# A change to a kernel

A Trainium2 kernel in raw Bass. Each change is traced through the code before it is run; then its result is given, and at the end why.

## The inputs

From the reference program:

~~~python
kernel_name = 'mk_decoder_postln_d1_seqx_r8_1b9ce9'
~~~

The reference program's inputs, by name, type and shape:

~~~text
x: float32 [32, 64, 512]
ctx_4096: float32 [32, 64, 512]
mask_BxSxS2_ff1: float32 [32, 64, 64]
L0_attn_Wq: float32 [512, 512]
L0_attn_bq: float32 [512]
L0_attn_Wk: float32 [512, 512]
L0_attn_bk: float32 [512]
L0_attn_Wv: float32 [512, 512]
L0_attn_bv: float32 [512]
L0_attn_Wo: float32 [512, 512]
L0_attn_bo: float32 [512]
L0_xattn_wq: float32 [512, 4096]
L0_xattn_wk: float32 [512, 1024]
L0_xattn_wv: float32 [512, 1024]
L0_xattn_wo: float32 [4096, 512]
L0_ffn_gate_w: float32 [16, 512]
L0_ffn_bias: float32 [16]
L0_ffn_Wg: float32 [16, 256, 512]
L0_ffn_Wu: float32 [16, 256, 512]
L0_ffn_Wd: float32 [16, 512, 256]
L0_ffn_Sg: float32 [256, 512]
L0_ffn_Su: float32 [256, 512]
L0_ffn_Sd: float32 [512, 256]
~~~

## The kernel

This version passes the check below. Parts that the changes do not touch are left out, as marked.

~~~python
import concourse.bass as bass
from concourse import mybir
from contextlib import ExitStack
F32, F16, U32 = mybir.dt.float32, mybir.dt.float16, mybir.dt.uint32
ALU, ACT, AX = mybir.AluOpType, mybir.ActivationFunctionType, mybir.AxisListType
B, S, D = 32, 64, 512
T = B * S
P = 128
NT = T // P
TQ = 4
NQ = NT // TQ
QT = TQ * P
KD = D // P
H1, HD1 = 32, 16
HG = P // HD1
H2, HKV, HD2 = 32, 8, 128
GQ = H2 // HKV
NE, TOPK, FI = 16, 4, 256
IB = FI // P
# ... lines 20 to 26 left out
WS = 64.0
OS = 64.0
# ... lines 29 to 31 left out
    def __init__(self, sem, body, rounds, post=(), steps=NQ):
        self.sem, self.body, self.rounds, self.post, self.steps = sem, list(body), rounds, list(post), steps
        self.index = {k: n for n, k in enumerate(self.body)}
# ... lines 35 to 39 left out
    def mark(self, instruction, name, step):
        order = self.post if step.i is None else self.body
        key = name if step.i is None else (step.q, name)
        assert order[self.cursor] == key, (order[self.cursor], key)
        self.cursor = (self.cursor + 1) % len(order)
        instruction.then_inc(self.sem, 1)
    def value(self, name, step, back=0):
        n = len(self.body)
        if step.i is None:
            if back == 0:
                return (self.rounds + 1) * n + self.post_index[name] + 1
            return self.rounds * n + self.index[(self.steps - back, name)] + 1
        q = step.q - back
        if q >= 0:
            return step.i * n + n + self.index[(q, name)] + 1
        return step.i * n + self.index[(q + self.steps, name)] + 1
class Step:
    def __init__(self, i, q):
        self.i, self.q = i, q
def events(per_step, extra=(), steps=NQ):
    out = []
    for q in range(steps):
        for name in per_step:
            out.append((q, name))
            for qq, after, names in extra:
                if qq == q and after == name:
                    out += [(q, x) for x in names]
    return out
def build(nc, x, xT, cT, maskf, wqT, bq, wkT, bk, wvT, bv, woT, bo, xwq, xwk, xwv, xwo,
# ... lines 69 to 71 left out
    with top:
        def sb(name, shape, dt=F32, where=top):
            return where.enter_context(nc.sbuf_tensor(name, shape, dt))
        def sem(name):
            return top.enter_context(nc.semaphore(name))
        bank = [top.enter_context(nc.psum_tensor(f"bank{n}", [P, 512], F32)) for n in range(8)]
# ... lines 78 to 94 left out
        def split_on_pool(pool, chain, raw, hi, lo, scale=None):
# ... lines 96 to 197 left out
        def self_attention(prefetch_ctx):
            NG, FW = H1 // HG, 3 * P
            with ExitStack() as ctx:
# ... lines 201 to 204 left out
                raw_o, wo_h, wo_l = raw_out[:, 0:D], out_h[:, 0:D], out_l[:, 0:D]
# ... lines 206 to 211 left out
                mx, sm, rs = b("mx", [P, 4, 8]), b("sm", [P, 4, 8]), b("rs", [P, TQ, HG, 1])
                vf, vh, vl = b("vf", [P, TQ, P]), b("vh", [P, TQ, P], F16), b("vl", [P, TQ, P], F16)
# ... lines 214 to 217 left out
                s_rf, s_ro, s_cn = sem("sa_s_rf"), sem("sa_s_ro"), sem("sa_s_cn")
                s_st, s_q0h, s_q0l, s_xq, s_acc = (sem("sa_" + n) for n in ("s_st0", "s_q0h", "s_q0l", "s_xq", "s_acc"))
                SB, PTB, PVB = [bank[2], bank[3]], [bank[4], bank[5]], bank[6]
                uses = ["k", "q", "v", "oT", "w0", "w1", "w2", "w3"]
# ... lines 222 to 233 left out
                freed = {"k": (AC, "kf"), "q": (DV, "ql"), "oT": (DV, "ol"), "v": (DV, "vf"),
# ... lines 235 to 237 left out
                def gbank(pe, name, st):
                    n = uses.index(name)
                    prev = uses[n - 2]
                    tl, ev = freed[prev]
                    back = 1 if n < 2 or (st.i is None and prev in ("k", "q", "v")) else 0
                    pe.wait_ge(tl.sem, tl.value(ev, st, back))
                    return bank[n % 2]
                def pair_values(copy, out, v, done):
                    for e in range(2):
                        for b2 in range(2):
                            rows, src = slice(64 * e, 64 * e + 64), slice(64 * b2, 64 * b2 + 64)
# ... lines 249 to 252 left out
                def _(sp):
# ... lines 254 to 266 left out
                    sp.dma_start(raw_o, woT[0:P, :]).then_inc(s_ro, 16)
                    sp.wait_ge(s_pre_v, 3)
                    with sp.Fori(0, NG) as i:
                        nxt = (i + 1) % NG
                        front_weights(nxt)
                        sp.wait_ge(DV.sem, DV.value("wol", Step(i, 0)))
                        met(sp)
                        sp.dma_start(raw_o, woT[bass.ds(nxt * P, P), :]).then_inc(s_ro, 16)
                        sp.wait_ge(DV.sem, DV.value("bc1", Step(i, 3)))
                        met(sp)
                    sp.wait_ge(s_ro, 16 * (NG + 1))
                def split_front_hi(act):
                    return act.activation(flat_f[1], flat_f[0], ACT.Copy, scale=WS)
                def split_front_lo(dve):
                    return dve.scalar_tensor_tensor(flat_f[2], flat_f[0], WS, flat_f[1], ALU.mult, ALU.subtract)
                @block.gpsimd
                def _(pool):
# ... lines 284 to 292 left out
                    def load(n):
                        src = views[n // NQ][0].rearrange("(k p) t -> p k t", p=P)
                        q = n % NQ
                        pool.dma_start(stage[n % 2][:, :, :], src[:, :, q * QT:(q + 1) * QT]).then_inc(s_stage[n % 2], 16)
# ... lines 297 to 322 left out
                def _(act):
                    act.wait_ge(s_st, 16)
                    act.activation(xh[:, :, 0:QT], stage[0][:, :, :], ACT.Copy).then_inc(s_q0h, 1)
# ... lines 326 to 330 left out
                    def back_p(st, js=J4):
                        for j in js:
                            act.wait_ge(PE.sem, PE.value(f"pt{j}", st))
                            act.wait_ge(PE.sem, PE.value("pv", st, 1))
                            AC.mark(act.activation(pth[:, j, :, :].rearrange("p a b -> p (a b)"), PTB[j % 2][:, :], ACT.Copy),
                                    f"pe{j}", st)
                    def back_o(st):
                        act.wait_ge(PE.sem, PE.value("oT", st))
                        act.wait_ge(PE.sem, PE.value("w3", st, 1))
                        AC.mark(act.activation(oh[:, :], bank[1][:, :], ACT.Copy), "oh", st)
                    def exponentials(st, js):
                        for j in js:
                            act.wait_ge(DV.sem, DV.value(f"sb{j}", st))
                            s2 = sc[:, j, :, :, :].rearrange("p a b c -> p (a b c)")
                            AC.mark(act.activation(s2, s2, ACT.Exp, scale=float(HD1) ** -0.5 / (WS * WS)), f"ex{j}", st)
                    with act.Fori(0, NG) as i:
                        for q in range(NQ):
# ... lines 348 to 367 left out
                            act.wait_ge(AC.sem, AC.value("vh", st))
# ... lines 369 to 374 left out
                            if q == 0:
                                act.wait_ge(s_ro, i * 16 + 16)
                                act.wait_ge(PE.sem, PE.value("w3", st))
# ... lines 378 to 381 left out
                def _(dve):
                    dve.wait_ge(s_q0h, 1)
                    dve.tensor_tensor(xl[:, :, 0:QT], stage[0][:, :, :], xh[:, :, 0:QT], ALU.subtract).then_inc(s_q0l, 1)
                    dve.wait_ge(s_pre_a, 1)
                    split_front_lo(dve).then_inc(s_pre_v, 1)
# ... lines 387 to 395 left out
                    def back_lo(st, j):
                        dve.wait_ge(AC.sem, AC.value(f"pe{j}", st))
                        h2 = pth[:, j, :, :].rearrange("p a b -> p (a b)")
                        DV.mark(dve.tensor_tensor(ptl[:, j, :, :].rearrange("p a b -> p (a b)"), PTB[j % 2][:, :], h2,
                                                  ALU.subtract), f"pl{j}", st)
                    def back_norm(st):
                        dve.wait_ge(PE.sem, PE.value("pv", st))
                        dve.wait_ge(DV.sem, DV.value("rc", st, 1))
# ... lines 404 to 411 left out
                    def back_add(st, tiles):
                        dve.wait_ge(s_acc, 1)
                        for t in tiles:
                            dve.wait_ge(PE.sem, PE.value(f"w{t}", st))
                            row = acc[:, t + TQ * ((st.q - 1) % NQ if st.i is not None else NQ - 1), :]
                            DV.mark(dve.scalar_tensor_tensor(row, bank[t % 2][:, :], 1 / (WS * WS), row, ALU.mult, ALU.add),
                                    f"w{t}", st)
                    def smax(st, j, part):
                        s3 = sc[:, j, :, :, :].rearrange("p a b c -> p (a b) c")
                        if part == "mn":
                            dve.wait_ge(PE.sem, PE.value(f"s{j}", st))
                            DV.mark(dve.tensor_tensor(s3, SB[j % 2][:, :].rearrange("p (a c) -> p a c", a=8),
                                                      caus[:, :].rearrange("p (a c) -> p a c", a=1).to_broadcast([P, 8, S]),
                                                      ALU.min), f"mn{j}", st)
                        elif part == "mx":
                            dve.wait_ge(DV.sem, DV.value(f"mn{j}", st))
                            DV.mark(dve.tensor_reduce(mx[:, j, :], s3, AX.X, ALU.max), f"mx{j}", st)
                        else:
                            dve.wait_ge(DV.sem, DV.value(f"mx{j}", st))
                            DV.mark(dve.tensor_tensor(s3, s3, mx[:, j, :].rearrange("p (a c) -> p a c", c=1)
                                                      .to_broadcast([P, 8, S]), ALU.subtract), f"sb{j}", st)
                    with dve.Fori(0, NG) as i:
                        for q in range(NQ):
# ... lines 435 to 462 left out
                            dve.wait_ge(AC.sem, AC.value("vh", st))
                            DV.mark(dve.tensor_tensor(vl[:, :, :], vf[:, :, :], vh[:, :, :], ALU.subtract), "vl", st)
                            dve.wait_ge(DV.sem, DV.value("vl", st))
                            pair_values(lambda o, v: dve.tensor_copy(o, v), vbl, vl, lambda m: DV.mark(m, "vb", st))
                            if q == 3:
                                dve.wait_ge(AC.sem, AC.value("wfh", st))
# ... lines 469 to 472 left out
                            if q == 0:
                                dve.wait_ge(AC.sem, AC.value("woh", st))
                                DV.mark(dve.scalar_tensor_tensor(wo_l, raw_o, WS, wo_h, ALU.mult, ALU.subtract), "wol", st)
# ... lines 476 to 478 left out
                            dve.wait_ge(DV.sem, DV.value("sum", st))
# ... lines 480 to 488 left out
                def _(pe):
# ... lines 490 to 499 left out
                    def back_p(st, js):
                        for j in js:
                            if j == 0:
                                pe.wait_ge(AC.sem, AC.value("ex3", st, 1))
                            if j < 2:
                                pe.wait_ge(DV.sem, DV.value(f"pl{j + 2}", st, 1))
                            else:
                                pe.wait_ge(DV.sem, DV.value(f"pl{j - 2}", st))
                            for t in range(TQ):
                                mm = pe.transpose(PTB[j % 2][:, t * P:(t + 1) * P],
                                                  sc[:, j, t, :, :].rearrange("p e k -> p (e k)"), ident[:, :])
                            PE.mark(mm, f"pt{j}", st)
                    def back_pv(st, ts=range(TQ)):
# ... lines 513 to 532 left out
                    def back_out(st):
                        pe.wait_ge(DV.sem, DV.value("ol", st))
                        if st.q == 1:
                            pe.wait_ge(DV.sem, DV.value("wol", st, 1))
                        for t in range(TQ):
                            o = gbank(pe, f"w{t}", st)
                            tok = slice(t * P, (t + 1) * P)
                            PE.mark(three_pass(pe, o[:, :], [(oh[:, tok], ol[:, tok], wo_h, wo_l)]), f"w{t}", st)
                    def scores(st, js):
                        for j in js:
                            if j < 2:
                                pe.wait_ge(DV.sem, DV.value(f"mn{j + 2}", st, 1))
                            else:
                                pe.wait_ge(DV.sem, DV.value(f"mn{j - 2}", st))
# ... lines 547 to 553 left out
                    with pe.Fori(0, NG) as i:
                        for q in range(NQ):
                            st = Step(i, q)
                            if q == 0:
                                pe.wait_ge(DV.sem, DV.value("wfl", st, 1))
# ... lines 559 to 583 left out
                    back_p(st, J4)
                    back_pv(st)
                    back_turn(st)
                    back_out(st)
        def cross_attention():
            NG = HKV
            FW = GQ * HD2 + 2 * HD2
            with ExitStack() as ctx:
                def b(name, shape, dt=F32):
                    return sb("xa_" + name, shape, dt, ctx)
                raw_f, wf_h, wf_l = (blocks(z, KD)(FW) for z in (raw_front, front_h, front_l))
                flat_f = [z[:, 0:KD * FW] for z in (raw_front, front_h, front_l)]
                raw_o, wo_h, wo_l = (blocks(z, GQ)(D) for z in (raw_out, out_h, out_l))
                cs, sn = b("cs", [P, S]), b("sn", [P, S])
                NR = 1 + GQ
                x0 = [b(f"x0_{r}", [P, QT]) for r in range(NR)]
                xs = [b(f"xs_{r}", [P, QT]) for r in range(NR)]
                rr = [b(f"rr_{r}", [P, QT]) for r in range(2)]
                rkh, rkl = b("rkh", [P, 2 * TQ, S], F16), b("rkl", [P, 2 * TQ, S], F16)
                rqh, rql = (b(n, [P, GQ // 2, 2 * TQ, 2, S], F16) for n in ("rqh", "rql"))
                sc = b("sc", [P, 2, TQ, 2, S])
                mx, sm, rs = b("mx", [P, 2, 8]), b("sm", [P, 2, 8]), b("rs", [P, 2, 8])
                vh, vl = b("vh", [P, TQ, P], F16), b("vl", [P, TQ, P], F16)
                pth, ptl = b("pth", [P, 2, TQ, P], F16), b("ptl", [P, 2, TQ, P], F16)
                oh, ol = b("oh", [P, GQ, QT], F16), b("ol", [P, GQ, QT], F16)
# ... lines 609 to 650 stand in the diff
                        c = 0
                        for w, n in ((xwq, GQ * HD2), (xwk, HD2), (xwv, HD2)):
                            sp.dma_start(raw_f[:, :, c:c + n],
                                         w.rearrange("(k p) n -> p k n", p=P)[:, :, bass.ds(g * n, n)]).then_inc(s_rf, 16)
                            c += n
                    def out_weights(g):
                        sp.dma_start(raw_o[:, :, :], xwo[bass.ds(g * GQ * HD2, GQ * HD2), :]
                                     .rearrange("(h p) n -> p h n", p=P)).then_inc(s_ro, 16)
                    sp.dma_start(cs[:, :], cosT).then_inc(s_cn, 16)
                    sp.dma_start(sn[:, :], sinT).then_inc(s_cn, 16)
                    out_weights(0)
# ... lines 662 to 668 stand in the diff
                        met(sp)
                    sp.wait_ge(s_ro, 16 * (NG + 1))
                def split_front_hi(act):
                    return act.activation(flat_f[1], flat_f[0], ACT.Copy, scale=WS)
                def split_front_lo(dve):
                    return dve.scalar_tensor_tensor(flat_f[2], flat_f[0], WS, flat_f[1], ALU.mult, ALU.subtract)
                @block.gpsimd
                def _(pool):
                    s_zero = sem("xa_zero")
                    for z in (sc, vh):
                        pool.memset(z[:], 0.0)
                    pool.memset(vl[:], 0.0).then_inc(s_zero, 1)
# ... lines 681 to 683 left out
                    with pool.Fori(0, NG) as i:
                        for q in range(NQ):
                            st = Step(i, q)
                            for r in range(NR):
                                pool.wait_ge(AC.sem, AC.value(f"r{r}", st))
                                xr = xs[r][:, :].rearrange("p (a s) -> p a s", s=S)
                                PO.mark(pool.tensor_tensor(xr, xr, sn[:, :].rearrange("p (a s) -> p a s", a=1)
                                                           .to_broadcast([P, QT // S, S]), ALU.mult), f"sm{r}", st)
                            pool.wait_ge(DV.sem, DV.value("rc", st))
                            s4 = sc[:, :, :, :, :].rearrange("p h t b k -> p (h t b) k")
                            PO.mark(pool.tensor_tensor(s4, s4, rs[:, :, :].rearrange("p h (t a) -> p (h t) a", a=1)
                                                       .to_broadcast([P, 16, S]), ALU.mult), "nm", st)
                @block.scalar
                def _(act):
                    AC.start(act)
                    def back_p(st):
                        for h in range(2):
                            act.wait_ge(PE.sem, PE.value(f"pt{h}", st))
# ... lines 702 to 709 stand in the diff
                            AC.mark(act.activation(heads(oh, tp, b2), PVB[c][:, :].rearrange("p (t h s) -> p t h s", t=2, h=GQ),
                                                   ACT.Copy), f"hi{c}", st)
                    def copies(st, r):
# ... lines 713 to 720 stand in the diff
                        act.wait_ge(DV.sem, DV.value(f"ra{r}", st))
                        if r == 0:
                            act.wait_ge(PE.sem, PE.value("s1", st, 1))
                        AC.mark(act.activation(rotated(rkh, rqh, r), rr[r % 2][:, :].rearrange("p (a s) -> p a s", s=S),
                                               ACT.Copy), f"h{r}", st)
# ... lines 726 to 743 stand in the diff
                            for h in range(2):
# ... lines 745 to 756 stand in the diff
                    DV.start(dve)
                    def back_p_lo(st):
                        for h in range(2):
                            dve.wait_ge(AC.sem, AC.value(f"pe{h}", st))
# ... lines 761 to 768 stand in the diff
                                                      heads(oh, tp, b2), ALU.subtract), f"lo{c}", st)
                    def back_add(st, ts=range(TQ)):
# ... lines 771 to 782 stand in the diff
                        dve.wait_ge(DV.sem, DV.value(f"cm{r}", st))
                        dve.wait_ge(DV.sem, DV.value(f"l{r - 2}", st) if r >= 2 else DV.value(f"l{NR - 1}", st, 1))
                        DV.mark(dve.tensor_tensor(rr[r % 2][:, :], x0[r][:, :], xs[r][:, :], ALU.add), f"ra{r}", st)
                    def rotated_lo(st, r):
                        dve.wait_ge(AC.sem, AC.value(f"h{r}", st))
                        DV.mark(dve.tensor_tensor(rotated(rkl, rql, r), rr[r % 2][:, :].rearrange("p (a s) -> p a s", s=S),
                                                  rotated(rkh, rqh, r), ALU.subtract), f"l{r}", st)
                    def smax(st, h, part):
                        s3 = sc[:, h, :, :, :].rearrange("p a b c -> p (a b) c")
                        if part == "mn":
                            bnd = bound[:, 2 * TQ * st.q:2 * TQ * (st.q + 1), :]
                            dve.wait_ge(PE.sem, PE.value(f"s{h}", st))
                            DV.mark(dve.tensor_tensor(s3, SB[h][:, :].rearrange("p (a c) -> p a c", a=8), bnd, ALU.min),
                                    f"mn{h}", st)
                        elif part == "mx":
                            dve.wait_ge(DV.sem, DV.value(f"mn{h}", st))
                            DV.mark(dve.tensor_reduce(mx[:, h, :], s3, AX.X, ALU.max), f"mx{h}", st)
                        else:
                            dve.wait_ge(DV.sem, DV.value(f"mx{h}", st))
                            DV.mark(dve.tensor_tensor(s3, s3, mx[:, h, :].rearrange("p (a c) -> p a c", c=1)
                                                      .to_broadcast([P, 8, S]), ALU.subtract), f"sb{h}", st)
# ... lines 804 to 850 stand in the diff
                    PE.start(pe)
                    def back_p(st):
                        pe.wait_ge(PO.sem, PO.value("nm", st, 1))
                        for h in range(2):
                            pe.wait_ge(DV.sem, DV.value(f"lo{2 + h}", st, 1))
                            for t in range(TQ):
                                mm = pe.transpose(PTB[h][:, t * P:(t + 1) * P],
                                                  sc[:, h, t, :, :].rearrange("p b k -> p (b k)"), ident[:, :])
                            PE.mark(mm, f"pt{h}", st)
                    def back_pv(st):
                        pe.wait_ge(DV.sem, DV.value("pl1", st))
                        pe.wait_ge(DV.sem, DV.value("vl", st, 1))
                        for c in range(4):
                            tp, b2 = c // 2, c % 2
                            if c < 2:
                                pe.wait_ge(DV.sem, DV.value(f"lo{c}", st, 1))
                            rows = slice(64 * b2, 64 * b2 + 64)
                            for t2 in range(2):
                                t = 2 * tp + t2
# ... lines 870 to 879 stand in the diff
                            tok = slice(t * P, (t + 1) * P)
# ... lines 881 to 887 stand in the diff
                            mm = three_pass(pe, SB[h][:, 64 * bb:64 * bb + 64],
                                            [(rqh[:, h, bb, :, :].rearrange(pair), rql[:, h, bb, :, :].rearrange(pair),
                                              rkh[:, bb, :], rkl[:, bb, :])])
                        PE.mark(mm, f"s{h}", st)
                    with pe.Fori(0, NG) as i:
                        for q in range(NQ):
                            st = Step(i, q)
                            if q == 0:
                                pe.wait_ge(DV.sem, DV.value("wfl", st, 1))
                            tok = slice(q * QT, (q + 1) * QT)
                            for r in range(NR):
                                if r == NR - 1:
                                    back_p(st)
                                o = gbank(pe, f"r{r}", st)
                                c = GQ * HD2 if r == 0 else (r - 1) * HD2
# ... lines 903 to 908 stand in the diff
                                tk = slice(q * QT + t * P, q * QT + (t + 1) * P)
                                mm = three_pass(pe, o[:, t * P:(t + 1) * P],
# ... lines 911 to 920 stand in the diff
                    back_out(st)
        def shared_weights(m):
            s_w, s_c, s_ch = sem("se_w"), sem("se_c"), sem("se_chain")
            def prefetch(sp):
# ... lines 925 to 929 left out
                for dst, src in ((m.count, iota), (m.tile_no, tileno), (m.part_no, partno), (m.limits, limits), (m.spare, spare), (m.ones, ones),
                                 (m.lower, lower)):
                    sp.dma_start(dst[:, :], src).then_inc(s_c, 16)
                sp.wait_ge(s_c, 16 * 10)
            def prepare(pool):
                chain = chained(pool, s_ch)
                pool.wait_ge(s_w, 32)
                for raw, hi, lo, n in ((raw_front, front_h, front_l, KD * 2 * FI), (raw_out, out_h, out_l, IB * D)):
                    split_on_pool(pool, chain, raw[:, 0:n], hi[:, 0:n], lo[:, 0:n], WS)
# ... lines 939 to 941 left out
        def moe_buffers(where):
            def b(name, shape, dt=F32):
                return sb("moe_" + name, shape, dt, where)
# ... lines 945 to 964 left out
        def expert_weights(sp, m, tile, par, s_rf, s_ro, front=True, outer=True):
# ... lines 966 to 969 left out
            if outer:
                sp.dma_start(m.raw_o[par].rearrange("p (k n) -> p k n", k=IB),
                             ed[bass.ds(e * FI, FI), :].rearrange("(k p) n -> p k n", p=P)).then_inc(s_ro, 16)
# ... lines 973 to 988 left out
        def route_and_shared(m):
            with ExitStack() as ctx:
# ... lines 991 to 1003 left out
                slotf, col, row = b("slotf", [P, TOPK, NT]), b("col", [P, TOPK, NT]), b("row", [P, TOPK, NT])
                filled, empty, turn_no = b("filled", [P, COLS]), b("empty", [P, COLS]), b("turn_no", [P, COLS])
                NR = 8
# ... lines 1007 to 1010 left out
                tl = b("tl", [P, TQ, D], F16)
# ... lines 1012 to 1014 left out
                wo_h, wo_l = (blocks(w, IB)(D) for w in (out_h, out_l))
# ... lines 1016 to 1022 left out
                PE = Timeline(sem("ro_pe"), [], 0,
# ... lines 1024 to 1027 left out
                AC = Timeline(sem("ro_act"), [], 0, ["th0", "sig"] + shared_act[0] + ["th1", "th2"] + shared_act[1]
                              + ["part0", "part1", "part2", "part3", "th3", "part4", "part5"] + shared_act[2][:2]
                              + ["part6", "part7"] + shared_act[2][2:] + ["wfh"] + shared_act[3] + ["xh0", "xh1"])
                DV = Timeline(sem("ro_dve"), [], 0,
# ... lines 1032 to 1036 left out
                PO = Timeline(sem("ro_pool"), [], 0, ["tl0"] + quad("zl", 0, IB) + ["tl1", "tl2"] + quad("zl", 1, IB)
# ... lines 1038 to 1042 left out
                def _(sp):
                    for q in range(NQ):
# ... lines 1045 to 1047 left out
                        wait(sp, PO, f"tl{q}")
                        sp.dma_start(rows[:, :, D:2 * D], tl[:, :, :]).then_inc(s_x, 16)
# ... lines 1050 to 1090 left out
                def _(act):
                    def high_tokens(q):
                        if q:
                            act.wait_ge(s_x, 32 * q)
                            wait(act, PO, f"tl{q - 1}")
                        AC.mark(act.activation(th, acc[:, q * TQ:(q + 1) * TQ, :], ACT.Copy), f"th{q}", N0)
                    def part_numbers(*groups):
                        for g in groups:
                            wait(act, DV, f"col{g}")
                            AC.mark(act.activation(part_at[g % 2][:, :, :], at_col[g % 2][:, :, :], ACT.Copy,
                                                   scale=m.part_no[:, 0:1]), f"part{g}", N0)
# ... lines 1102 to 1113 left out
                    AC.mark(act.activation(sg[:, :, :].rearrange("p t e -> p (t e)"), bank[0][:, 0:NT * NE], ACT.Exp,
                                           scale=-1 / WS), "sig", N0)
# ... lines 1116 to 1129 left out
                    for half in range(2):
                        dst, src = turned(m, 0, 0, half)
                        AC.mark(act.activation(dst, src, ACT.Copy), f"xh{half}", N0)
                @block.vector
                def _(dve):
# ... lines 1135 to 1165 left out
                    dve.tensor_scalar(gh[:, :, :], raw[:, :, :], WS, None, ALU.mult).then_inc(s_g, 1)
# ... lines 1167 to 1247 left out
                    wait(dve, AC, "wfh")
# ... lines 1249 to 1252 left out
                    for half in range(2):
                        dst, src = turned(m, 0, 1, half)
# ... lines 1255 to 1257 left out
                def _(pe):
                    def place_picks(*groups):
                        for g in groups:
                            wait(pe, PO, f"tile{g}")
                            wait(pe, AC, f"part{g}")
                            wait(pe, DV, f"row{g}")
# ... lines 1264 to 1280 left out
                    def back(q):
# ... lines 1282 to 1319 left out
        def experts(m):
            NR, U = NTILES // 2, 2
            with ExitStack() as ctx:
# ... lines 1323 to 1330 left out
                s_rf, s_ro, s_rows, s_yo = ([sem(f"mo_{n}{j}") for j in range(2)] for n in ("rf", "ro", "rows", "yo"))
# ... lines 1332 to 1346 left out
                            sp.wait_ge(DV.sem, DV.value("wfl", st, 1))
                            met(sp)
                            expert_weights(sp, m, tile, q, s_rf[q], None, outer=False)
                            sp.wait_ge(DV.sem, DV.value("wol", st))
# ... lines 1351 to 1406 left out
                def _(act):
# ... lines 1408 to 1412 left out
                    with act.Fori(0, NR) as i:
                        for q in range(U):
# ... lines 1415 to 1427 left out
                            for half in range(2):
                                dst, src = turned(m, nx, 0, half)
# ... lines 1430 to 1433 left out
                def _(dve):
# ... lines 1435 to 1439 left out
                    with dve.Fori(0, NR) as i:
                        for q in range(U):
# ... lines 1442 to 1448 left out
                            dve.wait_ge(AC.sem, AC.value("woh", st))
                            DV.mark(dve.scalar_tensor_tensor(m.wo_l[q], m.raw_o[q], WS, m.wo_h[q], ALU.mult, ALU.subtract), "wol", st)
                            dve.wait_ge(AC.sem, AC.value("wfh", st))
                            DV.mark(dve.scalar_tensor_tensor(m.wf_l[nx], m.raw_f[nx], WS, m.wf_h[nx], ALU.mult, ALU.subtract), "wfl", st)
                            product(1)
                            dve.wait_ge(PE.sem, PE.value("turn", st))
                            for half in range(2):
                                dst, src = turned(m, nx, 1, half)
# ... lines 1457 to 1460 left out
                def _(pe):
                    PE.start(pe)
                    def back_out(st):
                        par = (st.q + 1) % 2
                        pe.wait_ge(PO.sem, PO.value("zl1", st, 1))
                        pe.wait_ge(DV.sem, DV.value("wol", st, 1))
                        for h in range(SH):
                            if h == 0:
                                pe.wait_ge(AC.sem, AC.value("y0", st, 1))
                            else:
                                pe.wait_ge(DV.sem, DV.value("y1", st, 1))
                            tok = slice(h * P, (h + 1) * P)
                            PE.mark(three_pass(pe, bank[2 + h][:, :], [(zh[par][:, n, tok], zl[par][:, n, tok], wo[par][0][:, n, :],
                                                                        wo[par][1][:, n, :]) for n in range(IB)]), f"y{h}", st)
# ... lines 1475 to 1491 left out
        def combine_and_normalise(m):
            with ExitStack() as ctx:
# ... lines 1494 to 1539 left out
                            PO.mark(pool.tensor_tensor(part[0][q % 2][:, :], part[0][q % 2][:, :], part[1][q % 2][:, :], ALU.add), "sum", st)
                @block.scalar
                def _(act):
# ... lines 1543 to 1547 left out
                    with act.Fori(0, NQ) as i:
                        for q in range(TQ):
# ... lines 1550 to 1552 left out
                            act.wait_ge(PO.sem, PO.value("sum", st, 2))
                            for h in range(2):
                                AC.mark(act.activation(part[h][q % 2][:, :], rows[q][:, 2 + h, :], ACT.Copy,
                                                       scale=m.w4[:, i * TQ + q, 2 + h:3 + h]), f"part{h}", st)
# ... lines 1557 to 1594 left out
                            dve.wait_ge(PO.sem, PO.value("sum", st))
# ... lines 1596 to 1691 left out
~~~

## The check

Each version is built for the chip and then run in the instruction-level simulator with its race detector on. The run must end, and the outputs must be finite and agree with the reference within bounds. A version can fail by a data race, a semaphore race, a deadlock, NaN or inf, wrong values, a read of memory that it has not written, or a refusal by the build. The simulator fills memory that was never written with NaN and refuses most reads of bytes that still belong to an earlier tile. The race detector takes semaphore waits and drains, with what follows from them, as order. Queue order serves between TensorE's matmuls and transposes, except in the row-tile case below; on another engine it does not order a compute instruction's write after an earlier compute instruction's read, whatever the distance. It also counts as data races, when nothing orders them, two engines on one PSUM bank and 32-partition quadrant, reads included; two matmuls from different row tiles of one tiling mode into one bank and quadrant; and two Pool instructions in which different Q7 cores both read or both write the same 16 partitions, the cores being counted from each operand's start partition. A wait on an engine's compute instruction covers its earlier compute instructions. Most reads of SBUF or PSUM bytes last written under another tensor's name are refused, padding included.

## Change 1, to the kernel above

~~~diff
--- before.py
+++ after.py
@@ -609,42 +609,32 @@
                 s_rf, s_ro, s_cn = sem("xa_s_rf"), sem("xa_s_ro"), sem("xa_s_cn")
                 SB, PTB, PVB = [bank[2], bank[3]], [bank[4], bank[5]], [bank[6], bank[7], bank[4], bank[5]]
                 names = [f"r{r}" for r in range(NR)]
-                uses = names + ["v", "w0", "w1", "w2", "w3"]
-                PE = Timeline(sem("xa_pe"), events(names[:-1] + ["pt0", "pt1", names[-1], "v", "pv0", "pv1", "pv2", "pv3",
-                                                                 "s0", "s1", "w0", "w1", "w2", "w3"]), NG,
+                home = {"r0": bank[2], "r1": bank[3], "r2": bank[0], "r3": bank[1], "r4": bank[2], "v": bank[3],
+                        "w0": bank[0], "w1": bank[1], "w2": bank[0], "w3": bank[1]}
+                PE = Timeline(sem("xa_pe"), events(names[:-1] + ["pt0", "pt1", names[-1], "pv0", "pv1", "pv2", "pv3", "v",
+                                                                 "w0", "w1", "s0", "s1", "w2", "w3"]), NG,
                               ["pt0", "pt1", "pv0", "pv1", "pv2", "pv3", "w0", "w1", "w2", "w3"])
-                act_order, rope_order = [], []
-                for r in range(NR):
-                    if r == NR - 1:
-                        act_order += ["pe0", "pe1"]
-                        rope_order += ["pl0", "pl1"]
-                    act_order += [f"r{r}"] + ([f"h{r - 2}"] if r >= 2 else [])
-                    rope_order += [f"cm{r}"] + ([f"ra{r - 1}"] if r >= 1 else []) + ([f"l{r - 2}"] if r >= 2 else [])
-                AC = Timeline(sem("xa_act"), events(act_order + [f"h{NR - 2}", f"h{NR - 1}", "hi0", "hi1", "hi2", "hi3",
-                                                                 "vh", "ex0", "ex1"],
-                                                    [(3, "vh", ["wfh"]), (0, "ex1", ["woh"])]), NG,
+                AC = Timeline(sem("xa_act"), events(["r0", "r1", "h0", "r2", "h1", "r3", "pe0", "pe1", "h2", "r4", "hi0", "hi1",
+                                                     "h3", "hi2", "hi3", "vh", "h4", "ex0", "ex1"],
+                                                    [(3, "h4", ["wfh"]), (1, "r1", ["woh"])]), NG,
                               ["pe0", "pe1", "hi0", "hi1", "hi2", "hi3"])
-                DV = Timeline(sem("xa_dve"), events(rope_order + [f"l{NR - 2}", f"ra{NR - 1}", f"l{NR - 1}",
-                                                                  "lo0", "lo1", "lo2", "lo3", "mn0", "vl", "mn1", "mx0",
-                                                                  "sb0", "w0", "mx1", "sb1", "w1", "w2", "w3", "sum", "rc"],
-                                                    [(3, "w1", ["wfl"]), (0, "w3", ["wol"])]), NG,
+                DV = Timeline(sem("xa_dve"), events(["cm0", "cm1", "ra0", "l0", "cm2", "ra1", "l1", "cm3", "ra2", "pl0", "pl1", "l2",
+                                                     "cm4", "ra3", "lo0", "lo1", "l3", "ra4", "lo2", "lo3", "vl", "l4", "w0", "w1",
+                                                     "mn0", "mn1", "mx0", "sb0", "mx1", "sb1", "w2", "sum", "rc", "w3"],
+                                                    [(3, "w0", ["wfl"]), (1, "l0", ["wol"])]), NG,
                               ["pl0", "pl1", "lo0", "lo1", "lo2", "lo3", "w0", "w1", "w2", "w3"])
                 PO = Timeline(sem("xa_pool"), events([f"sm{r}" for r in range(NR)] + ["nm"]), NG)
-                freed = {n: (AC, n) for n in names}
-                freed["v"] = (DV, "vl")
-                freed.update({f"w{t}": (DV, f"w{t}") for t in range(TQ)})
+                freed = {"r0": ("mn0", 1), "r1": ("mn1", 1), "r2": ("w2", 1), "r3": ("w3", 1), "r4": ("cm0", 0), "v": ("cm1", 0),
+                         "w0": ("cm2", 0), "w1": ("cm3", 0), "w2": ("w0", 0), "w3": ("w1", 0)}
                 block = ctx.enter_context(nc.Block())
                 def heads(o, tp, b2):
                     return o[:, :, :].rearrange("p h (t b s) -> p t b h s", t=TQ, b=2)[:, 2 * tp:2 * tp + 2, b2, :, :]
                 def rotated(keys, queries, r):
                     return keys[:, :, :] if r == 0 else queries[:, (r - 1) // 2, :, (r - 1) % 2, :]
                 def gbank(pe, name, st):
-                    n = uses.index(name)
-                    prev = uses[n - 2]
-                    tl, ev = freed[prev]
-                    back = 1 if n < 2 or (st.i is None and not prev.startswith("w")) else 0
-                    pe.wait_ge(tl.sem, tl.value(ev, st, back))
-                    return bank[n % 2]
+                    event, back = freed[name]
+                    pe.wait_ge(DV.sem, DV.value(event, st, 1 if st.i is None and name in ("w0", "w1") else back))
+                    return home[name]
                 @block.sync
                 def _(sp):
                     def front_weights(g):
@@ -662,7 +652,7 @@
                     with sp.Fori(0, NG) as i:
                         nxt = (i + 1) % NG
                         front_weights(nxt)
-                        sp.wait_ge(DV.sem, DV.value("wol", Step(i, 0)))
+                        sp.wait_ge(DV.sem, DV.value("wol", Step(i, 1)))
                         met(sp)
                         out_weights(nxt)
                         sp.wait_ge(DV.sem, DV.value("wfl", Step(i, 3)))
@@ -702,8 +692,8 @@
                             act.wait_ge(PE.sem, PE.value("pv3", st, 1))
                             AC.mark(act.activation(pth[:, h, :, :].rearrange("p a b -> p (a b)"), PTB[h][:, :], ACT.Copy, scale=OS),
                                     f"pe{h}", st)
-                    def back_o(st):
-                        for c in range(4):
+                    def back_o(st, cs_):
+                        for c in cs_:
                             tp, b2 = c // 2, c % 2
                             act.wait_ge(PE.sem, PE.value(f"pv{c}", st))
                             act.wait_ge(PE.sem, PE.value("w3", st, 1))
@@ -713,8 +703,7 @@
                         act.wait_ge(PE.sem, PE.value(f"r{r}", st))
                         if r == 0:
                             act.wait_ge(DV.sem, DV.value(f"ra{NR - 1}", st, 1))
-                        src = bank[r % 2]
-                        act.activation(x0[r][:, :], src[:, :], ACT.Copy)
+                        src = home[f"r{r}"]
                         act.activation(xs[r][0:64, :], src[64:128, :], ACT.Copy)
                         AC.mark(act.activation(xs[r][64:128, :], src[0:64, :], ACT.Copy), f"r{r}", st)
                     def rotated_hi(st, r):
@@ -726,18 +715,26 @@
                     with act.Fori(0, NG) as i:
                         for q in range(NQ):
                             st = Step(i, q)
-                            for r in range(NR):
-                                if r == NR - 1:
-                                    back_p(st)
-                                copies(st, r)
-                                if r >= 2:
-                                    rotated_hi(st, r - 2)
-                            rotated_hi(st, NR - 2)
-                            rotated_hi(st, NR - 1)
-                            back_o(st)
-                            act.wait_ge(PE.sem, PE.value("pv3", st))
-                            AC.mark(act.activation(vh[:, :, :].rearrange("p t n -> p (t n)"), bank[uses.index("v") % 2][:, :],
+                            copies(st, 0)
+                            copies(st, 1)
+                            if q == 1:
+                                act.wait_ge(s_ro, i * 16 + 16)
+                                act.wait_ge(PE.sem, PE.value("w3", st, 1))
+                                AC.mark(act.activation(wo_h[:, :, :], raw_o[:, :, :], ACT.Copy, scale=WS), "woh", st)
+                            rotated_hi(st, 0)
+                            copies(st, 2)
+                            rotated_hi(st, 1)
+                            copies(st, 3)
+                            back_p(st)
+                            rotated_hi(st, 2)
+                            copies(st, 4)
+                            back_o(st, (0, 1))
+                            rotated_hi(st, 3)
+                            back_o(st, (2, 3))
+                            act.wait_ge(PE.sem, PE.value("v", st))
+                            AC.mark(act.activation(vh[:, :, :].rearrange("p t n -> p (t n)"), home["v"][:, :],
                                                    ACT.Copy, scale=1 / WS), "vh", st)
+                            rotated_hi(st, 4)
                             if q == 3:
                                 act.wait_ge(s_rf, i * 48 + 48)
                                 AC.mark(split_front_hi(act), "wfh", st)
@@ -745,12 +742,8 @@
                                 act.wait_ge(DV.sem, DV.value(f"sb{h}", st))
                                 s2 = sc[:, h, :, :, :].rearrange("p a b c -> p (a b c)")
                                 AC.mark(act.activation(s2, s2, ACT.Exp, scale=float(HD2) ** -0.5), f"ex{h}", st)
-                            if q == 0:
-                                act.wait_ge(s_ro, i * 16 + 16)
-                                act.wait_ge(PE.sem, PE.value("w3", st))
-                                AC.mark(act.activation(wo_h[:, :, :], raw_o[:, :, :], ACT.Copy, scale=WS), "woh", st)
                     back_p(Step(None, 0))
-                    back_o(Step(None, 0))
+                    back_o(Step(None, 0), range(4))
                 @block.vector
                 def _(dve):
                     dve.wait_ge(s_cn, 32)
@@ -761,8 +754,8 @@
                             DV.mark(dve.scalar_tensor_tensor(ptl[:, h, :, :].rearrange("p a b -> p (a b)"), PTB[h][:, :], OS,
                                                              pth[:, h, :, :].rearrange("p a b -> p (a b)"), ALU.mult,
                                                              ALU.subtract), f"pl{h}", st)
-                    def back_lo(st):
-                        for c in range(4):
+                    def back_lo(st, cs_):
+                        for c in cs_:
                             tp, b2 = c // 2, c % 2
                             dve.wait_ge(AC.sem, AC.value(f"hi{c}", st))
                             DV.mark(dve.tensor_tensor(heads(ol, tp, b2), PVB[c][:, :].rearrange("p (t h s) -> p t h s", t=2, h=GQ),
@@ -771,12 +764,12 @@
                         for t in ts:
                             dve.wait_ge(PE.sem, PE.value(f"w{t}", st))
                             row = acc[:, t + TQ * ((st.q - 1) % NQ if st.i is not None else NQ - 1), :]
-                            DV.mark(dve.scalar_tensor_tensor(row, bank[uses.index(f"w{t}") % 2][:, :], 1 / (WS * OS), row,
+                            DV.mark(dve.scalar_tensor_tensor(row, home[f"w{t}"][:, :], 1 / (WS * OS), row,
                                                              ALU.mult, ALU.add), f"w{t}", st)
                     def cosine(st, r):
                         dve.wait_ge(AC.sem, AC.value(f"r{r}", st))
                         xr = x0[r][:, :].rearrange("p (a s) -> p a s", s=S)
-                        DV.mark(dve.tensor_tensor(xr, xr, cs[:, :].rearrange("p (a s) -> p a s", a=1)
+                        DV.mark(dve.tensor_tensor(xr, home[f"r{r}"][:, :].rearrange("p (a s) -> p a s", s=S), cs[:, :].rearrange("p (a s) -> p a s", a=1)
                                                   .to_broadcast([P, QT // S, S]), ALU.mult), f"cm{r}", st)
                     def rotate(st, r):
                         dve.wait_ge(PO.sem, PO.value(f"sm{r}", st))
@@ -804,47 +797,55 @@
                     with dve.Fori(0, NG) as i:
                         for q in range(NQ):
                             st = Step(i, q)
-                            for r in range(NR):
-                                if r == NR - 1:
-                                    back_p_lo(st)
-                                cosine(st, r)
-                                if r >= 1:
-                                    rotate(st, r - 1)
-                                if r >= 2:
-                                    rotated_lo(st, r - 2)
-                            rotated_lo(st, NR - 2)
-                            rotate(st, NR - 1)
-                            rotated_lo(st, NR - 1)
-                            back_lo(st)
-                            smax(st, 0, "mn")
-                            dve.wait_ge(AC.sem, AC.value("vh", st))
-                            DV.mark(dve.scalar_tensor_tensor(vl[:, :, :].rearrange("p t n -> p (t n)"),
-                                                             bank[uses.index("v") % 2][:, :], 1 / WS,
-                                                             vh[:, :, :].rearrange("p t n -> p (t n)"), ALU.mult, ALU.subtract),
-                                    "vl", st)
-                            smax(st, 1, "mn")
-                            for h in range(2):
-                                smax(st, h, "mx")
-                                smax(st, h, "sb")
-                                back_add(st, [h])
-                            if q == 3:
-                                dve.wait_ge(AC.sem, AC.value("wfh", st))
-                                DV.mark(split_front_lo(dve), "wfl", st)
-                            back_add(st, [2, 3])
-                            if q == 0:
+                            cosine(st, 0)
+                            cosine(st, 1)
+                            rotate(st, 0)
+                            rotated_lo(st, 0)
+                            if q == 1:
                                 dve.wait_ge(AC.sem, AC.value("woh", st))
                                 DV.mark(dve.scalar_tensor_tensor(wo_l[:, :, :].rearrange("p a b -> p (a b)"),
                                                                  raw_o[:, :, :].rearrange("p a b -> p (a b)"), WS,
                                                                  wo_h[:, :, :].rearrange("p a b -> p (a b)"),
                                                                  ALU.mult, ALU.subtract), "wol", st)
+                            cosine(st, 2)
+                            rotate(st, 1)
+                            rotated_lo(st, 1)
+                            cosine(st, 3)
+                            rotate(st, 2)
+                            back_p_lo(st)
+                            rotated_lo(st, 2)
+                            cosine(st, 4)
+                            rotate(st, 3)
+                            back_lo(st, (0, 1))
+                            rotated_lo(st, 3)
+                            rotate(st, 4)
+                            back_lo(st, (2, 3))
+                            dve.wait_ge(AC.sem, AC.value("vh", st))
+                            DV.mark(dve.scalar_tensor_tensor(vl[:, :, :].rearrange("p t n -> p (t n)"),
+                                                             home["v"][:, :], 1 / WS,
+                                                             vh[:, :, :].rearrange("p t n -> p (t n)"), ALU.mult, ALU.subtract),
+                                    "vl", st)
+                            rotated_lo(st, 4)
+                            back_add(st, [0])
+                            if q == 3:
+                                dve.wait_ge(AC.sem, AC.value("wfh", st))
+                                DV.mark(split_front_lo(dve), "wfl", st)
+                            back_add(st, [1])
+                            smax(st, 0, "mn")
+                            smax(st, 1, "mn")
+                            for h in range(2):
+                                smax(st, h, "mx")
+                                smax(st, h, "sb")
+                            back_add(st, [2])
                             dve.wait_ge(AC.sem, AC.value("ex1", st))
                             DV.mark(dve.tensor_reduce(sm[:, :, :], sc[:, :, :, :, :].rearrange("p h t b k -> p h (t b) k"), AX.X,
                                                       ALU.add), "sum", st)
                             dve.wait_ge(DV.sem, DV.value("sum", st))
                             DV.mark(dve.reciprocal(rs[:, :, :], sm[:, :, :]), "rc", st)
+                            back_add(st, [3])
                     st = Step(None, 0)
                     back_p_lo(st)
-                    back_lo(st)
+                    back_lo(st, range(4))
                     back_add(st)
                 @block.tensor
                 def _(pe):
@@ -870,10 +871,10 @@
                                 mm = three_pass(pe, PVB[c][:, t2 * 256:(t2 + 1) * 256],
                                                 [(vh[rows, t, :], vl[rows, t, :], pth[rows, :, t, :], ptl[rows, :, t, :])])
                             PE.mark(mm, f"pv{c}", st)
-                    def back_out(st):
+                    def back_out(st, ts=range(TQ)):
                         if st.q == 1:
-                            pe.wait_ge(DV.sem, DV.value("wol", st, 1))
-                        for t in range(TQ):
+                            pe.wait_ge(DV.sem, DV.value("wol", st))
+                        for t in ts:
                             if t % 2 == 0:
                                 pe.wait_ge(DV.sem, DV.value(f"lo{t + 1}", st))
                             o = gbank(pe, f"w{t}", st)
@@ -881,7 +882,7 @@
                             PE.mark(three_pass(pe, o[:, :], [(oh[:, h, tok], ol[:, h, tok], wo_h[:, h, :], wo_l[:, h, :])
                                                              for h in range(GQ)]), f"w{t}", st)
                     def scores(st, h):
-                        pe.wait_ge(DV.sem, DV.value(f"mn{h}", st, 1))
+                        pe.wait_ge(DV.sem, DV.value("cm4" if h == 0 else "vl", st))
                         pe.wait_ge(DV.sem, DV.value(f"l{2 * h + 2}", st))
                         for bb in range(2 * TQ):
                             pair = "p a s -> p (a s)"
@@ -903,6 +904,7 @@
                                 ah, al = (ch, cl) if r == 0 else (xh, xl)
                                 PE.mark(three_pass(pe, o[:, :], [(wf_h[:, k, c:c + P], wf_l[:, k, c:c + P], ah[:, k, tok],
                                                                   al[:, k, tok]) for k in range(KD)]), f"r{r}", st)
+                            back_pv(st)
                             o = gbank(pe, "v", st)
                             c = (GQ + 1) * HD2
                             for t in range(TQ):
@@ -911,10 +913,10 @@
                                                 [(ch[:, k, tk], cl[:, k, tk], wf_h[:, k, c:c + P], wf_l[:, k, c:c + P])
                                                  for k in range(KD)])
                             PE.mark(mm, "v", st)
-                            back_pv(st)
+                            back_out(st, (0, 1))
                             scores(st, 0)
                             scores(st, 1)
-                            back_out(st)
+                            back_out(st, (2, 3))
                     st = Step(None, 0)
                     back_p(st)
                     back_pv(st)
~~~

### Trace

1. Hunks, in order.
- Timelines: new event orders for PE, AC, DV. `home` fixes banks: r0, r4 in 2; r1, v in 3; r2, w0, w2 in 0; r3, w1, w3 in 1. `freed` now names only DV events.
- SP: waits for `wol` of `Step(i, 1)` before `out_weights(nxt)`.
- ACT: `back_o` takes pieces; `copies` drops the x0 copy and reads `home`; body reordered; `woh` moves to q=1; `vh` waits for PE `v`.
- DVE: `back_lo` takes pieces; `back_add` and `cosine` read `home`; body reordered; `wol` at q=1.
- PE: pv before v; w0, w1 before the scores, w2, w3 after; `wol` waited for in the same step; the score gates become `cm4` and `vl`.

2. Do the marks follow the lists?
- ACT issues r0 r1 [woh, q=1] h0 r2 h1 r3 pe0 pe1 h2 r4 hi0 hi1 h3 hi2 hi3 vh h4 [wfh, q=3] ex0 ex1, equal to the list.
- DVE issues cm0 cm1 ra0 l0 [wol] cm2 ra1 l1 cm3 ra2 pl0 pl1 l2 cm4 ra3 lo0 lo1 l3 ra4 lo2 lo3 vl l4 w0 [wfl] w1 mn0 mn1 mx0 sb0 mx1 sb1 w2 sum rc w3, equal.
- PE issues r0-r3 pt0 pt1 r4 pv0-3 v w0 w1 s0 s1 w2 w3, equal. The post lists are unchanged and the tails issue every piece.
- No printed line of `cross_attention` still uses `uses` or `act_order`.

3. Bank 2 carries r0, r4, s0. r0 waits for `mn0` one step back, the last reader of s0. r4 waits for `cm0`, which waits for AC `r0`, so both readers are done. s0 waits for `cm4`, behind AC `r4`. Bank 3 carries r1 (after `mn1` back 1), v (after `cm1`), s1 (after `vl`, itself behind `vh`). Each user is gated.

4. Banks 0 and 1. r2 waits for DV `w2` back 1, w0 for `cm2`, w2 for `w0` of the same step; bank 1 likewise. Tail question: w0 there waits only for `cm2` of body step 3, yet DVE `w2` of that step reads bank 0 later. Before `gbank`, `back_out` runs `pe.wait_ge(DV.sem, DV.value(f"lo{t + 1}", st))`, with st the tail: a post event, (rounds+1)*n+4, after all body events. Body w2 and w3 are covered. Tail w2 and w3 wait for tail w0 and w1.

5. Can ACT and DVE be on one bank together? The Trainium skill's PSUM page counts even two reads on one bank and quadrant as a collision. `cosine` begins with `dve.wait_ge(AC.sem, AC.value(f"r{r}", st))`, marked on the second xs copy, and ACT does not return to that bank before PE refills it behind `cm`. `vl` waits for `vh`, `lo` for `hi`, `pl` for `pe`. Banks 4-7 keep their gates: pt after lo2/lo3 back 1, pv2/pv3 after pl1, pv0/pv1 after lo0/lo1 back 1. No pair is left unordered.

6. x0 has a new first writer. `cosine` writes x0[r], last read by DVE `ra{r}` a step earlier, and queue order does not cover that write. ACT `copies(st, 0)` waits for `ra4` back 1, now the last ra of the step; AC r{r} follows it and cosine waits for AC r{r}. The chain covers all five buffers, and the xs writes too. x0 is written before `ra` reads it. The operands are one PSUM fp32 view [P,8,64] and one SBUF broadcast, within the single PSUM input that VectorE allows; `cs` is loaded behind `dve.wait_ge(s_cn, 32)`.

7. rr: ra0 and ra1 wait for l4 back 1, which follows l3; ra2, ra3, ra4 wait for l0, l1, l2. Each l waits for its h, so the ACT reads are included. rkh and rqh: h0 waits for PE s1 back 1, itself behind l4, and later h follow that wait. s0 needs r0, r1, r2 and waits for l2; s1 waits for l4.

8. vh and vl: pv in step q reads the previous step's values behind `vl` back 1. New `vh` waits for PE `v`, issued after pv3, so it cannot overwrite early. The removed wait for pv3 is implied. wfh at q=3 overwrites wf_h; ACT has passed PE `v`, the last reader of the front weights. `wfl` follows `wfh`, and PE at the next q=0 waits for `wfl` back 1.

9. oh and ol: hi waits for PE w3 back 1. w0, w1 read tokens 0-255 (tp=0, pieces 0 and 1) behind lo1; hi2/hi3 and lo2/lo3 write tokens 256-511, and w2 waits for lo3. The halves are disjoint.

10. Output weights. The w events at (i,0) serve the previous group's step 3; those at (i,1) are the first for group i. `woh` at (i,1) waits for w3 of (i,0), since back is 1, so old weights are not replaced early. w0 at (i,1) waits for `wol` of the same step. At i=0 q=0 the old contents of wo_h and wo_l are read as before this change, with woh later in both versions. Middle trip i=3: ACT waits for s_ro 64; loads 0..3 give 64, and load 4 is issued only after `wol` (3,1), behind that wait. Last trip: the final prefetch brings 144 = 16*(8+1). At the tail the group 7 weights stand.

11. sc: mn0 waits for s0, after this step's pt0/pt1, which waited for Pool `nm` back 1. sm, rs and mx are covered by rc → nm → pt → s → mn. `rc` now comes before w3, and nm still waits for rc. The acc rows come back a whole round later, behind PE w gated by DV events.

12. Is there a wait cycle? In order: PE r0-r3; ACT r0, r1; cm0, cm1; Pool sm; ra; h. r4 needs only cm0. pt needs nm back 1; pe, pl, then pv. cm4 needs ACT r4, which follows h2, which needs ra2, already ahead of pl0. lo0 needs hi0; l3 needs h3, after hi1; ra4 precedes lo2. v needs cm1; vh; vl; h4 needs ra4; l4. w0 needs lo1, and at q=1 wol, whose woh needs only the previous w3 and the load. DV wfl between w0 and w1 needs ACT wfh, behind h4. s0 and s1 need cm4, l2, vl, l4. PE w2 needs DV w0. mn, mx, sb, ex, sum, rc follow. Next r2 and r3 need w2 and w3. Every edge points backwards. SP waits for wol (i,1), then wfl (i,3), in DVE order. No cycle.

13. PE row tiles: pv keeps one 64-row half per bank (6 and 4 low, 7 and 5 high), and v goes to bank 3. No accumulation group is split, since each matmul sequence finishes before the next use of its bank.

14. No fault was found. The left-out lines of `Timeline` start and `met` are unchanged and not judged. The riskiest new access is `cosine` reading PSUM beside ACT and writing x0; its wait for AC r{r}, with ACT's wait for `ra4` back 1, closes it. The tail's early `cm2` wait is closed by the `lo1` wait. The forecast is a pass.

Verdict before the run: it passes the check (chance of passing: 87 in 100).

### Result

The version passed the check. It also gave the right result on a Trainium2 chip.

## Why change 1 passed

A near version failed with a data race:

~~~text
PsumBankConflict: PSUM bank conflict (core 0): Activation READ(bank0) and the earlier DVE READ(bank0) both use PSUM bank 0, partitions 64-95, and nothing orders them: the earlier instruction is DVE instruction #624 and engine Activation is only synchronized with DVE instructions through #623.
Prior Instruction I-3725 : DVE TensorTensor wait:S[xa_pe]>=R[DVE_tmp_3722] out=[dt.float32@xa_x0_0_set:[[512, 128], [1, 512]]] in=[dt.float32@bank0_set:[[512, 128], [1, 512]], dt.float32@xa_cs_set:[[64, 128], [0, 8], [1, 64]]] op=AluOpType.mult  update:S[xa_dve]++1
[cut]
~~~

From that version to this one (the hunks that bear on the fault; 6 others are left out):

~~~diff
--- before.py
+++ after.py
@@ -624,7 +625,6 @@
                               ["pl0", "pl1", "lo0", "lo1", "lo2", "lo3", "w0", "w1", "w2", "w3"])
                 PO = Timeline(sem("xa_pool"), events([f"sm{r}" for r in range(NR)] + ["nm"]), NG)
-                freed = {f"r{n}": [(AC, f"r{n}"), (DV, f"cm{n}")] for n in range(NR)}
-                freed["v"] = [(DV, "vl")]
-                freed.update({f"w{t}": [(DV, f"w{t}")] for t in range(TQ)})
+                freed = {"r0": ("mn0", 1), "r1": ("mn1", 1), "r2": ("w2", 1), "r3": ("w3", 1), "r4": ("cm0", 0), "v": ("cm1", 0),
+                         "w0": ("cm2", 0), "w1": ("cm3", 0), "w2": ("w0", 0), "w3": ("w1", 0)}
                 block = ctx.enter_context(nc.Block())
                 def heads(o, tp, b2):
@@ -768,10 +765,10 @@
                             dve.wait_ge(PE.sem, PE.value(f"w{t}", st))
                             row = acc[:, t + TQ * ((st.q - 1) % NQ if st.i is not None else NQ - 1), :]
-                            DV.mark(dve.scalar_tensor_tensor(row, bank[uses.index(f"w{t}") % 2][:, :], 1 / (WS * OS), row,
+                            DV.mark(dve.scalar_tensor_tensor(row, home[f"w{t}"][:, :], 1 / (WS * OS), row,
                                                              ALU.mult, ALU.add), f"w{t}", st)
                     def cosine(st, r):
-                        dve.wait_ge(PE.sem, PE.value(f"r{r}", st))
+                        dve.wait_ge(AC.sem, AC.value(f"r{r}", st))
                         xr = x0[r][:, :].rearrange("p (a s) -> p a s", s=S)
-                        DV.mark(dve.tensor_tensor(xr, bank[r % 2][:, :].rearrange("p (a s) -> p a s", s=S), cs[:, :].rearrange("p (a s) -> p a s", a=1)
+                        DV.mark(dve.tensor_tensor(xr, home[f"r{r}"][:, :].rearrange("p (a s) -> p a s", s=S), cs[:, :].rearrange("p (a s) -> p a s", a=1)
                                                   .to_broadcast([P, QT // S, S]), ALU.mult), f"cm{r}", st)
                     def rotate(st, r):
~~~

The easiest place to break was the new PSUM read in `cosine`. Change 1 drops ACT's x0 copy, so DVE now reads the same bank as ACT's two xs copies. The rule comes from the stated check and from the Trainium skill's PSUM page: two engines on one bank and 32-partition quadrant collide, reads against reads included.

The near version began `cosine` with `dve.wait_ge(PE.sem, PE.value(f"r{r}", st))`, the same PE event that `copies` waits for, so both readers could start together. Its message names the DVE TensorTensor that waits on xa_pe, reads bank0 and writes x0_0, against an unnamed Activation read on partitions 64-95. That read is likely `src[64:128, :]` of the r0 copies.

This version waits `dve.wait_ge(AC.sem, AC.value(f"r{r}", st))`, an event marked on the second xs copy, and a wait on it covers the first. The other direction holds because ACT meets the bank again only after PE refills it: r4 in bank 2 waits for `("cm0", 0)`, v in bank 3 for `("cm1", 0)`, and w0 and w1 for `cm2` and `cm3`. Each cm now implies that ACT is done, which also makes a DVE event alone enough in `freed`. After r4, s0 waits for `cm4`. `vl` likewise waits for `vh`.

The trace in hindsight. Step 5 decided it, naming the read-read collision and the AC r{r} wait that the near version lacked. Recounted and sound: the tail event (rounds+1)*n+4, s_ro 64 at i=3 and 144 at the end, rope buffers gated by l4, l0, l1 and l2, and the pv halves in banks 6, 4 and 7, 5. Step 14 rightly left `Timeline` start and `met` unjudged; their lines are not printed, and steps 3, 4 and 12 lean on the start for the first trip's back-1 waits. The simulator pass settles those waits and the absence of a cycle for the simulator; the separate chip run gave the right result there.

To carry over. When a change makes a second engine read a PSUM bank directly instead of an SBUF copy, check that its wait is on the first reader's completion and not on the shared producer, and that the bank's next use is gated by the last reader.
